# A change to a kernel

A Trainium2 kernel in Tile for eight cores. Each change is traced through the code before it is run; then its result is given, and at the end why.

## The inputs

From the reference program:

~~~python
kernel_name = 'mk_flamingo_gated_d1_seqx_r4_896e5e'
~~~

The reference program's inputs, by name, type and shape, before any split over the cores:

~~~text
x: bfloat16 [32, 256, 256]
ctx_1024: bfloat16 [32, 256, 256]
g_xattn: bfloat16 [1]
g_ffn: bfloat16 [1]
L0_xattn_Wq: bfloat16 [256, 256]
L0_xattn_bq: bfloat16 [256]
L0_xattn_Wk: bfloat16 [256, 256]
L0_xattn_bk: bfloat16 [256]
L0_xattn_Wv: bfloat16 [256, 256]
L0_xattn_bv: bfloat16 [256]
L0_xattn_Wo: bfloat16 [256, 256]
L0_xattn_bo: bfloat16 [256]
L0_ffn_w_gate: bfloat16 [768, 256]
L0_ffn_w_up: bfloat16 [768, 256]
L0_ffn_w_down: bfloat16 [256, 768]
~~~

## The kernel

This version passes the check below.

~~~python
import numpy as np
import ml_dtypes
import concourse.bass as bass
from concourse import mybir
from concourse.kernels.custom_comms.operand import get_peer_info
from concourse.libnrt import PhysicalAddress, logical_to_physical_core_id
F32 = mybir.dt.float32
BF = mybir.dt.bfloat16
I16 = mybir.dt.int16
U16 = mybir.dt.uint16
I8 = mybir.dt.int8
ALU = mybir.AluOpType
ACTF = mybir.ActivationFunctionType
AX = mybir.AxisListType
G8 = [list(range(8))]
W = 178
QMAX = 32767.0
def input_shard_spec():
    c = ("core_a", "core_b", "hbm")
    return {"x": (c, None, None), "ctx_1024": (c, None, None), "L0_ffn_w_gate": (c, None), "L0_ffn_w_up": (c, None), "L0_ffn_w_down": (None, c)}
def _consts():
    bf = ml_dtypes.bfloat16
    p = np.arange(128)
    ident = np.eye(128)
    perm = np.zeros((128, 128))
    perm[p, p ^ 8] = 1.0
    inv = 1.0 / 10000.0 ** (np.arange(0, 16, 2) / 16.0)
    f = np.arange(256)[:, None] * inv[None, :]
    emb = np.concatenate([f, f], -1)
    cos, sin = np.cos(emb).T, np.sin(emb).T
    sin = sin * np.where(np.arange(16) < 8, -1.0, 1.0)[:, None]
    cos, sin = np.tile(cos, (8, 1)), np.tile(sin, (8, 1))
    j = np.arange(W)
    m0 = (np.abs(p[:, None] - j[None]) <= 50)
    m1 = (np.abs(p[:, None] + 50 - j[None]) <= 50)
    mneg = np.where(np.concatenate([m0, m1], 1), 0.0, -240000.0)
    ones = np.zeros((128, 2, 32))
    ones[:, 0, :16] = 1
    ones[:, 1, 16:] = 1
    big = np.concatenate([ident, perm, cos, sin, mneg, ones.reshape(128, 64), m0 * 3.3e38, m1 * 3.3e38], 1).astype(bf)
    me = ((p // 16) % 2 == 0)
    f32 = np.concatenate([ident, np.stack([me, ~me], 1)], 1).astype(np.float32)
    return np.ascontiguousarray(big), np.ascontiguousarray(f32)
def kernel(tc, ins, outs):
    nc = tc.nc
    strict = [0]
    class Ordered:
        def __init__(self, eng):
            self.eng, self.last = eng, None
        def __getattr__(self, k):
            f = getattr(self.eng, k)
            def call(*a, **kw):
                r = f(*a, **kw)
                if strict[0]:
                    if self.last is not None and hasattr(r, "ins"):
                        tc.add_manual_dep(r.ins, self.last.ins.name, mybir.DependencyInfo(mybir.DependencyClass.NoSync, mybir.DependencyReason.DATA), reason="order")
                    if strict[0] == 1:
                        self.last = r
                return r
            return call
    V, S, P, T = Ordered(nc.vector), Ordered(nc.scalar), nc.gpsimd, Ordered(nc.tensor)
    out = outs[0]
    big_np, f32_np = _consts()
    cb_d = nc.inline_tensor(big_np, name="cbig")
    cf_d = nc.inline_tensor(f32_np, name="cf32")
    NB = big_np.shape[1]
    with tc.sbuf_pool(name="c", bufs=1) as cp, tc.sbuf_pool(name="w", bufs=3) as wp, tc.psum_pool(name="ps", bufs=1) as pp:
        n = [0]
        def bigps(dt=F32, cols=1024):
            n[0] += 1
            return pp.tile([128, cols], dt, name=f"b{n[0]}", tag="big", bufs=3)
        def sps(shape, dt=F32):
            n[0] += 1
            return pp.tile(shape, dt, name=f"s{n[0]}", tag="g", bufs=2)
        def after(x, y):
            tc.add_manual_dep(x.ins, y.ins.name, mybir.DependencyInfo(mybir.DependencyClass.NoSync, mybir.DependencyReason.DATA), reason="order")
        table = [None, None]
        def act(o, i, f, **kw):
            r = S.activation(o, i, f, **kw)
            tc.add_manual_dep(r.ins, table[0].ins.name, mybir.DependencyInfo(mybir.DependencyClass.NoSync, mybir.DependencyReason.DATA), reason="act table")
            table[1] = r
            return r
        def load_table(name):
            r = S.preload_act_table_set(name)
            if table[1] is not None:
                tc.add_manual_dep(r.ins, table[1].ins.name, mybir.DependencyInfo(mybir.DependencyClass.NoSync, mybir.DependencyReason.DATA), reason="act table")
            table[0] = r
        g2 = cp.tile([128, 2], BF, name="g2")
        xt = cp.tile([128, 8, 256], BF, name="xt")
        ct = cp.tile([128, 8, 256], BF, name="ct", tag="L2")
        wn = cp.tile([128, 4, 2, 256], BF, name="wn")
        cb = cp.tile([128, NB], BF, name="cb")
        cf = cp.tile([128, 130], F32, name="cf")
        b6 = cp.tile([4, 128], BF, name="b6")
        b2 = cp.tile([2, 128], BF, name="b2")
        bo = cp.tile([128, 256], BF, name="bo")
        wff = cp.tile([128, 704], BF, name="wff")
        def lw(i, k):
            nc.scalar.dma_start(out=wn[:, i], in_=ins["L0_xattn_" + k].rearrange("(c p) f -> p c f", p=128))
        def lx(dst, k, h):
            nc.sync.dma_start(out=dst[:, 4 * h : 4 * h + 4], in_=ins[k][2 * h : 2 * h + 2].rearrange("b (h p) f -> p (b h) f", p=128))
        lx(xt, "x", 0)
        lw(0, "Wk")
        nc.sync.dma_start(out=cb[:, 0:256], in_=cb_d[:, 0:256])
        lw(1, "Wq")
        lx(ct, "ctx_1024", 0)
        for i, k in enumerate(("bk", "bq", "bv")):
            nc.gpsimd.dma_start(out=b6[2 * i : 2 * i + 2, :] if i < 2 else b2[:], in_=ins["L0_xattn_" + k].rearrange("(c p) -> c p", p=128))
        nc.sync.dma_start(out=cb[:, 256:], in_=cb_d[:, 256:])
        lw(2, "Wv")
        nc.sync.dma_start(out=cf[:], in_=cf_d[:, :])
        lx(xt, "x", 1)
        lx(ct, "ctx_1024", 1)
        lw(3, "Wo")
        load_table("natural_log_exp_and_others")
        vp = cp.tile([128, 8, 8, 2, 32], BF, name="vp", tag="L1")
        V.memset(vp[:], 0.0)
        V.memset(wff[96:128, 0:512], 0.0)
        for i, k in enumerate(("g_xattn", "g_ffn")):
            nc.gpsimd.dma_start(out=g2[:, i : i + 1], in_=ins[k][:].partition_broadcast(128))
        nc.gpsimd.dma_start(out=bo[:], in_=ins["L0_xattn_bo"][:].partition_broadcast(128))
        for i, k in enumerate(("w_gate", "w_up")):
            nc.gpsimd.dma_start(out=wff[0:96, i * 256 : i * 256 + 256], in_=ins["L0_ffn_" + k][:, :])
        nc.gpsimd.dma_start(out=wff[:, 512:704].rearrange("p (c f) -> p c f", f=96), in_=ins["L0_ffn_w_down"].rearrange("(c p) f -> p c f", p=128))
        ident, perm = cb[:, 0:128], cb[:, 128:256]
        tab = cb[:, 256:768].rearrange("p (v f) -> p v f", v=2)
        mneg = cb[:, 768 : 768 + 2 * W]
        ones2 = cb[:, 768 + 2 * W : 768 + 2 * W + 64].rearrange("p (a b) -> p a b", a=2)
        mask = cb[:, 832 + 2 * W : 832 + 4 * W]
        identf, me = cf[:, 0:128], cf[:, 128:130]
        onesf = cp.tile([1, 128], F32, name="onesf")
        V.memset(onesf[:], 1.0)
        wT = cp.tile([128, 4, 2, 2, 256], BF, name="wT")
        def wtrans(i, eng):
            nv = 2 if i < 2 else 1
            ps = bigps(BF, 2048)[:, 0 : nv * 512] if nv == 2 else sps([128, 512], BF)[:]
            for v in range(nv):
                for kc in range(2):
                    for oc in range(2):
                        o = v * 512 + kc * 256 + oc * 128
                        T.transpose(ps[:, o : o + 128], wn[:, i, oc, kc * 128 : kc * 128 + 128], perm if v else ident)
            eng(wT[:, i, 0:nv].rearrange("p v k f -> p (v k f)"), ps)
        cT = cp.tile([128, 2, 1024], BF, name="cT", tag="L4")
        xT = cp.tile([128, 2, 1024], BF, name="xT")
        def trans_half(src, dst, h, eng):
            ps = sps([128, 2, 512], BF)
            for kc in range(2):
                for t in range(4):
                    T.transpose(ps[:, kc, t * 128 : t * 128 + 128], src[:, 4 * h + t, kc * 128 : kc * 128 + 128], ident)
            eng(dst[:, :, h * 512 : h * 512 + 512], ps[:])
        half = cp.tile([128, 2], F32, name="half")
        V.memset(half[:], -0.5)
        def ln_tiles(nt):
            n[0] += 1
            return cp.tile([128, nt, 6], F32, name=f"st{n[0]}"), cp.tile([128, nt, 2], F32, name=f"mv{n[0]}"), cp.tile([128, nt], F32, name=f"rs{n[0]}")
        def ln_stats(k, src, t0, tr):
            st, mv, rs = k
            for t in tr:
                V.bn_stats(st[:, t], src[:, t0 + t])
                V.bn_aggr(mv[:, t], st[:, t])
        def ln_rs(k, slow=False):
            st, mv, rs = k
            V.tensor_scalar_add(rs[:], mv[:, :, 1], 1e-5)
            if slow:
                P.tensor_tensor(out=rs[:], in0=rs[:], in1=half[:, 0:2], op=ALU.pow)
            else:
                act(rs[:], rs[:], ACTF.Ln)
                act(rs[:], rs[:], ACTF.Exp, scale=-0.5)
        def ln_out(k, src, dst, t0, tr):
            st, mv, rs = k
            for t in tr:
                V.tensor_scalar(out=dst[:, t0 + t], in0=src[:, t0 + t], scalar1=mv[:, t, 0:1], scalar2=rs[:, t : t + 1], op0=ALU.subtract, op1=ALU.mult)
        def layernorm(src, dst, t0, nt, slow=False):
            k = ln_tiles(nt)
            ln_stats(k, src, t0, range(nt))
            ln_rs(k, slow)
            ln_out(k, src, dst, t0, range(nt))
        xn = cp.tile([128, 8, 256], BF, name="xn", tag="L3")
        strict[0] = 1
        l0, l1 = ln_tiles(4), ln_tiles(4)
        wtrans(0, S.copy)
        ln_stats(l0, xt, 0, range(4))
        ln_rs(l0)
        trans_half(ct, cT, 0, V.tensor_copy)
        bps = sps([128, 4], BF)
        T.transpose(bps[:], b6[:], ident[0:4, 0:4])
        wtrans(1, S.copy)
        bcol = cp.tile([128, 6], BF, name="bcol")
        V.tensor_copy(bcol[:, 0:4], bps[:])
        ln_out(l0, xt, xn, 0, (0,))
        bps2 = sps([128, 8])
        T.matmul(bps2[:, 0:4], lhsT=ident, rhs=bcol[:, 0:4], start=True, stop=True)
        T.matmul(bps2[:, 4:8], lhsT=perm, rhs=bcol[:, 0:4], start=True, stop=True)
        bias = cp.tile([128, 2, 4], F32, name="bias")
        V.tensor_copy(bias[:].rearrange("p a b -> p (a b)"), bps2[:])
        ln_out(l0, xt, xn, 0, (1, 2, 3))
        kqT = cp.tile([128, 2, 2, 1024], BF, name="kqT")
        kT, qT = kqT[:, 0], kqT[:, 1]
        kE = cp.tile([128, 2, 2, 1024], BF, name="kE")
        last_add = [None]
        def qk_mm(i, h, blk, ps=None, vs=(0, 1)):
            src = (cT, xT)[i]
            if ps is None:
                ps = bigps()
            for v in vs:
                for kc in range(2):
                    T.matmul(ps[:, v * 512 : v * 512 + 512], lhsT=wT[:, i, v, kc, blk * 128 : blk * 128 + 128], rhs=src[:, kc, h * 512 : h * 512 + 512], start=kc == 0, stop=kc == 1)
            return ps
        def qk_evac(i, blk, ps):
            n[0] += 1
            tk = wp.tile([128, 2, 2, 2, 256], BF, name=f"tk{n[0]}", tag="A", bufs=3)
            for v in range(2):
                act(tk[:, 1, v], ps[:, v * 512 : v * 512 + 512].rearrange("p (a b) -> p a b", a=2), ACTF.Identity, bias=bias[:, v, i * 2 + blk : i * 2 + blk + 1])
            return tk
        def qk_rope(i, h, blk, tk):
            dst = (kT, qT)[i]
            t, kb = tk[:, 0], tk[:, 1]
            V.tensor_tensor(out=t, in0=kb, in1=tab.unsqueeze(2).to_broadcast([128, 2, 2, 256]), op=ALU.mult)
            qk_sum(i, h, blk, t)
        def qk_sum(i, h, blk, t):
            hs = slice(h * 512, h * 512 + 512)
            d = (kT, qT)[i][:, blk, hs]
            last_add[0] = V.tensor_add(d.rearrange("p (a b) -> p a b", a=2), t[:, 0], t[:, 1])
            if i == 0:
                for par in range(2):
                    (P if h else V).tensor_scalar(out=kE[:, par, blk, hs], in0=d, scalar1=me[:, par : par + 1], scalar2=1.0, op0=ALU.mult, op1=ALU.mult)
        def qk(i, h, blk, on_act):
            ps = qk_mm(i, h, blk)
            qk_rope(i, h, blk, qk_evac(i, blk, ps))
        def vproj(t0):
            ps = sps([128, 2, 256])
            for t in range(2):
                for kc in range(2):
                    T.matmul(ps[:, t], lhsT=cT[:, kc, (t0 + t) * 128 : (t0 + t) * 128 + 128], rhs=wT[:, 2, 0, kc], start=kc == 0, stop=kc == 1)
            p5 = ps[:].rearrange("p t (a b d) -> p t a b d", b=2, d=16)
            for par in range(2):
                V.tensor_copy(vp[:, t0 : t0 + 2, :, par, par * 16 : par * 16 + 16], p5[:, :, :, par])
        oT = cp.tile([128, 2, 1024], BF, name="oT")
        pex = {}
        last_o = [None]
        gd = cp.tile([128, 256], F32, name="gd")
        P.memset(gd[:], 0.0)
        def scores(b, blk):
            for par in range(2):
                tiles = [bigps(), bigps()]
                on_pe = par == 0 or b >= 2
                for rg in range(4 if on_pe else 0):
                    o = (rg % 2) * 512
                    T.matmul(tiles[rg // 2][:, o : o + 2 * W], lhsT=ident, rhs=mneg, start=True, stop=False, skip_group_check=True)
                for kt in range(2):
                    for rg in range(4):
                        o = (rg % 2) * 512 + kt * W
                        T.matmul(
                            tiles[rg // 2][:, o : o + W],
                            lhsT=kE[32 * rg : 32 * rg + 32, par, blk, b * 256 + kt * 128 : b * 256 + kt * 128 + 128],
                            rhs=qT[32 * rg : 32 * rg + 32, blk, b * 256 + kt * 78 : b * 256 + kt * 78 + W],
                            start=not on_pe, stop=kt == 1 or not on_pe, skip_group_check=True,
                        )
                for rp in range(2):
                    n[0] += 1
                    e = wp.tile([128, 1024], BF, name=f"e{n[0]}", tag="E", bufs=10)[:, 0 : 4 * W].rearrange("p (a b) -> p a b", a=2)
                    act(e, tiles[rp][:].rearrange("p (a b) -> p a b", a=2)[:, :, 0 : 2 * W], ACTF.Exp, scale=0.25)
                    if not on_pe:
                        V.tensor_tensor(out=e, in0=e, in1=mask.unsqueeze(1).to_broadcast([128, 2, 2 * W]), op=ALU.min)
                    pex[b, blk, par, rp] = e
        def pvs(b, blk):
            pv = sps([128, 512])
            for par in range(2):
                for kt in range(2):
                    for vd in range(2):
                        for rg in range(4):
                            T.matmul(
                                pv[32 * rg : 32 * rg + 32, vd * 256 + kt * 78 : vd * 256 + kt * 78 + W],
                                lhsT=ones2[:, par] if vd else vp[:, b * 2 + kt, blk * 4 + rg, par],
                                rhs=pex[b, blk, par, rg // 2][:, rg % 2, kt * W : kt * W + W],
                                start=(par == 0 and kt == 0 and vd == 0),
                                stop=(par == 1 and kt == 1 and vd == 1),
                                skip_group_check=True,
                                tile_position=(0, 32 * rg),
                            )
            ln = wp.tile([128, 256], F32, name="ln", bufs=2)
            ri = wp.tile([128, 256], F32, name="ri", bufs=2)
            act(ln[:], pv[:, 256:512], ACTF.Ln)
            act(ri[:], ln[:], ACTF.Exp, scale=-1.0)
            last_o[0] = V.tensor_tensor(out=oT[:, blk, b * 256 : b * 256 + 256], in0=pv[:, 0:256], in1=ri[:], op=ALU.mult)
            P.tensor_tensor(out=ln[:], in0=ln[:], in1=ln[:], op=ALU.mult)
            P.tensor_tensor(out=gd[:], in0=gd[:], in1=ln[:], op=ALU.add)
        xb = cp.tile([128, 8, 256], F32, name="xb")
        tbo = cp.tile([128, 256], F32, name="tbo")
        th = cp.tile([128, 2], F32, name="th")
        x1 = cp.tile([128, 8, 256], F32, name="x1")
        xn2 = cp.tile([128, 8, 256], BF, name="xn2")
        xnT = cp.tile([128, 2, 1024], BF, name="xnT")
        st1 = cp.tile([128, 4], F32, name="st1")
        def oproj_mm(b):
            ps = sps([128, 2, 256])
            for blk in range(2):
                for u in range(2):
                    T.matmul(ps[:, u], lhsT=oT[:, blk, (2 * b + u) * 128 : (2 * b + u) * 128 + 128], rhs=wT[:, 3, 0, blk], start=blk == 0 and u == 0, stop=blk == 1, skip_group_check=True)
            return ps
        def add_x(ps, t, u):
            V.scalar_tensor_tensor(out=x1[:, t + u], in0=ps[:, u], scalar=th[:, 0:1], in1=xb[:, t + u], op0=ALU.mult, op1=ALU.add)
        def oproj(b, slow=False):
            ps = oproj_mm(b)
            for u in range(2):
                add_x(ps, 2 * b, u)
            layernorm(x1, xn2, 2 * b, 2, slow)
        def slow_attention(b, blk):
            fo = oT[:].rearrange("p b f -> p (b f)")
            stage = sqa[:].bitcast(BF)
            ks, qs, vs = stage[:, 0, 0:512].rearrange("p (a f) -> p a f", a=2), stage[:, 0, 512:768], stage[:, 1, 0:512].rearrange("p (t f) -> p t f", t=2)
            S.copy(ks, kE[:].rearrange("p a b f -> p a (b f)")[:, :, bass.ds(blk * 1024 + b * 256, 256)])
            S.copy(qs, qT.rearrange("p b f -> p (b f)")[:, bass.ds(blk * 1024 + b * 256, 256)])
            for kt in range(2):
                S.copy(vs[:, kt], vp[:].rearrange("p t h a f -> p (t h a f)")[:, bass.ds(b * 1024 + blk * 256 + kt * 512, 256)])
            for qt in range(2):
                pv = sps([128, 128])
                for rg in range(4):
                    for par in range(2):
                        r = slice(32 * rg, 32 * rg + 32)
                        ps = sps([128, W])
                        T.matmul(ps[:], lhsT=qs[r, 128 * qt : 128 * qt + 128], rhs=ks[r, par, 78 * qt : 78 * qt + W], start=True, stop=True)
                        n[0] += 1
                        sf = wp.tile([128, 1024], F32, name=f"a{n[0]}", tag="A", bufs=3)
                        ew = wp.tile([128, 1024], BF, name=f"e{n[0]}", tag="E", bufs=10)
                        s = sf[:, 0:W]
                        mx, sm = sf[:, 200:201], sf[:, 201:202]
                        V.scalar_tensor_tensor(out=s, in0=mneg[:, qt * W : qt * W + W], scalar=1e25, in1=ps[:], op0=ALU.mult, op1=ALU.add)
                        V.tensor_reduce(out=mx, in_=s, axis=AX.X, op=ALU.max)
                        S.activation(mx, mx, ACTF.Identity, scale=-0.25)
                        S.activation(s, s, ACTF.Exp, scale=0.25, bias=mx, accum_out=sm)
                        V.reciprocal(sm, sm)
                        P.memset(ew[:, 0:256], 0.0)
                        S.activation(ew[:, 78 * qt : 78 * qt + W], s, ACTF.Identity, scale=sm)
                        pt = bigps(BF, 2048)
                        for kt in range(2):
                            T.transpose(pt[:, kt * 128 : kt * 128 + 128], ew[:, kt * 128 : kt * 128 + 128], ident)
                        S.copy(ew[:, 256:512], pt[:, 0:256])
                        for kt in range(2):
                            T.matmul(
                                pv[r, :],
                                lhsT=vs[:, kt, rg * 64 + par * 32 : rg * 64 + par * 32 + 32],
                                rhs=ew[:, 256 + kt * 128 : 384 + kt * 128],
                                start=(par == 0 and kt == 0),
                                stop=(par == 1 and kt == 1),
                                skip_group_check=True,
                                tile_position=(0, 32 * rg),
                            )
                S.copy(fo[:, bass.ds(blk * 1024 + b * 256 + qt * 128, 128)], pv[:])
        def xmax(b):
            V.tensor_reduce(out=st1[:, b : b + 1], in_=xn2[:, 2 * b : 2 * b + 2].rearrange("p a b -> p (a b)"), axis=AX.X, op=ALU.max, apply_absolute_value=True)
        def xtrans(b, stat=True):
            t = 2 * b
            if stat:
                xmax(b)
            ps = sps([128, 2, 256], BF)
            for u in range(2):
                for kc in range(2):
                    T.transpose(ps[:, kc, u * 128 : u * 128 + 128], xn2[:, t + u, kc * 128 : kc * 128 + 128], ident)
            S.copy(xnT[:, :, b * 256 : b * 256 + 256], ps[:])
        def warm(dm, k):
            for _ in range(k):
                T.matmul(dm[:, 0:512], lhsT=ident, rhs=cb[:, 0:512], start=True, stop=True)
        pk0 = qk_mm(0, 0, 0)
        ek0 = qk_evac(0, 0, pk0)
        ln_stats(l1, xt, 4, (0, 1))
        trans_half(xn, xT, 0, V.tensor_copy)
        pk1 = qk_mm(0, 0, 1, vs=(0,))
        qk_rope(0, 0, 0, ek0)
        pq0 = qk_mm(1, 0, 0)
        qk_mm(0, 0, 1, pk1, (1,))
        wtrans(2, V.tensor_copy)
        eq0 = qk_evac(1, 0, pq0)
        ek1 = qk_evac(0, 1, pk1)
        qk_rope(1, 0, 0, eq0)
        qk_rope(0, 0, 1, ek1)
        pq1 = qk_mm(1, 0, 1)
        eq1 = qk_evac(1, 1, pq1)
        strict[0] = 2
        qk_rope(1, 0, 1, eq1)
        scores(0, 0)
        vproj(0)
        ln_stats(l1, xt, 4, (2, 3))
        ln_rs(l1)
        ln_out(l1, xt, xn, 4, range(4))
        trans_half(ct, cT, 1, V.tensor_copy)
        scores(0, 1)
        vproj(2)
        e2 = cp.tile([128, 2], F32, name="e2")
        r = V.tensor_scalar(out=e2[:], in0=g2[:], scalar1=2.0, scalar2=60.0, op0=ALU.mult, op1=ALU.min)
        tc.add_manual_dep(r.ins, last_add[0].ins.name, mybir.DependencyInfo(mybir.DependencyClass.NoSync, mybir.DependencyReason.DATA), reason="order")
        act(e2[:], e2[:], ACTF.Exp)
        V.tensor_scalar_add(e2[:], e2[:], 1.0)
        V.reciprocal(e2[:], e2[:])
        V.tensor_scalar(out=th[:], in0=e2[:], scalar1=-2.0, scalar2=1.0, op0=ALU.mult, op1=ALU.add)
        pvs(0, 0)
        trans_half(xn, xT, 1, V.tensor_copy)
        qk(0, 1, 0, True)
        scores(1, 0)
        pvs(0, 1)
        wtrans(3, V.tensor_copy)
        bps = sps([128, 2], BF)
        T.transpose(bps[:], b2[:], ident[0:2, 0:2])
        V.tensor_copy(bcol[:, 4:6], bps[:])
        ps = sps([128, 256])
        for kc in range(2):
            T.matmul(ps[:], lhsT=bcol[:, 4 + kc : 5 + kc].to_broadcast([128, 128]), rhs=wT[:, 3, 0, kc], start=kc == 0, stop=kc == 1)
        V.tensor_tensor(out=tbo[:], in0=ps[:], in1=bo[:], op=ALU.add)
        V.tensor_scalar(out=tbo[:], in0=tbo[:], scalar1=th[:, 0:1], scalar2=None, op0=ALU.mult)
        def residual(b):
            P.tensor_tensor(out=xb[:, 2 * b : 2 * b + 2], in0=xt[:, 2 * b : 2 * b + 2], in1=tbo[:].unsqueeze(1).to_broadcast([128, 2, 256]), op=ALU.add)
        residual(0)
        qk(1, 1, 0, True)
        qk(0, 1, 1, True)
        scores(1, 1)
        residual(1)
        pvs(1, 0)
        qk(1, 1, 1, True)
        oproj(0)
        vproj(4)
        scores(2, 0)
        pvs(1, 1)
        residual(2)
        residual(3)
        xtrans(0)
        oproj(1)
        sblk = cp.tile([128, 22], F32, name="sblk")
        sinv = cp.tile([128, 22], F32, name="sinv")
        wq8 = cp.tile([128, 22, 32], I8, name="wq8")
        wdq = cp.tile([128, 704], BF, name="wdq")
        w3 = wff[:].rearrange("p (b k) -> p b k", k=32)
        first = V.tensor_reduce(out=sblk[:], in_=w3, axis=AX.X, op=ALU.max, apply_absolute_value=True)
        V.tensor_scalar(out=sblk[:], in0=sblk[:], scalar1=1.0 / 7.0, scalar2=1e-12, op0=ALU.mult, op1=ALU.max)
        V.reciprocal(sinv[:], sblk[:])
        V.tensor_tensor(out=wq8[:], in0=w3, in1=sinv[:].unsqueeze(2).to_broadcast([128, 22, 32]), op=ALU.mult)
        V.tensor_tensor(out=wdq[:].rearrange("p (b k) -> p b k", k=32), in0=wq8[:], in1=sblk[:].unsqueeze(2).to_broadcast([128, 22, 32]), op=ALU.mult)
        tc.add_manual_dep(first.ins, last_add[0].ins.name, mybir.DependencyInfo(mybir.DependencyClass.NoSync, mybir.DependencyReason.DATA), reason="order")
        vproj(6)
        scores(2, 1)
        pvs(2, 0)
        xtrans(1)
        scores(3, 0)
        pvs(2, 1)
        sgu_w = cp.tile([128, 4, 96], BF, name="sgu_w")
        sd_w = cp.tile([16, 1536], BF, name="sd_w")
        wgu = cp.tile([128, 4, 8, 96], BF, name="wgu")
        wdT = cp.tile([128, 6, 256], BF, name="wdT")
        def send_gu():
            ps = sps([128, 4, 96], BF)
            for i in range(4):
                T.transpose(ps[:, i], wdq[0:96, i * 128 : i * 128 + 128], ident[0:96, 0:96])
            V.tensor_copy(sgu_w[:], ps[:])
            with tc.collective(replica_groups=G8, shared_outs=[wgu[:]], sems=1) as cc:
                inc = cc.remote_dma_broadcast_einops(wgu[:], sgu_w[:], remote_sem=cc.sems[0], repeat="R p a f -> S p a R f")
                cc.wait_inc(cc.sems[0], inc, acquire=[wgu[:]])
        def send_down():
            for hf in range(2):
                ps = bigps(BF, 2048)[0:16, 0:768]
                for c in range(3):
                    for oc in range(2):
                        o = 512 + oc * 96
                        T.transpose(ps[:, c * 256 + oc * 128 : c * 256 + oc * 128 + 128], wdq[:, o : o + 96].rearrange("p (j c) -> p c j", c=6)[:, 3 * hf + c], ident)
                S.copy(sd_w[:, hf * 768 : hf * 768 + 768], ps)
            wd2 = wdT[:].rearrange("p c f -> p (c f)")
            with tc.collective(replica_groups=G8, shared_outs=[wd2], sems=1) as cc:
                inc = cc.remote_dma_broadcast_einops(wd2, sd_w[:], remote_sem=cc.sems[0], repeat="R j f -> S (R j) f")
                cc.wait_inc(cc.sems[0], inc, acquire=[wd2])
        oproj(2)
        scores(3, 1)
        send_gu()
        pvs(3, 0)
        pvs(3, 1)
        strict[0] = 1
        dm = bigps()
        ps = oproj_mm(3)
        kl = ln_tiles(2)
        for u in range(2):
            add_x(ps, 6, u)
        for u in range(2):
            V.bn_stats(kl[0][:, u], x1[:, 6 + u])
        for u in range(2):
            V.bn_aggr(kl[1][:, u], kl[0][:, u])
        xtrans(2, False)
        ln_rs(kl)
        xmax(2)
        warm(dm, 7)
        load_table("exp_and_others")
        for u in range(2):
            V.tensor_scalar(out=xn2[:, 6 + u], in0=x1[:, 6 + u], scalar1=kl[1][:, u, 0:1], scalar2=kl[2][:, u : u + 1], op0=ALU.subtract, op1=ALU.mult)
        xmax(3)
        xtrans(3, False)
        def gsend(loc, k):
            nm = f"gm{n[0]}"
            n[0] += 1
            ev = cp.tile([128, 8, k], F32, name=nm + "e")
            lm = cp.tile([128, k], F32, name=nm + "l")
            with tc.collective(replica_groups=G8, shared_outs=[ev[:]], sems=1) as cc:
                (recv,) = cc.sems
                inc = cc.remote_dma_broadcast_einops(ev[:], loc[:], remote_sem=recv, repeat="R p f -> S p R f")
                cc.wait_inc(recv, inc, acquire=[ev[:]])
            return nm, ev, lm, k
        def gfinish(g, fill=None):
            nm, ev, lm, k = g
            n[0] += 1
            V.tensor_reduce(out=lm[:], in_=ev[:].rearrange("p r k -> p k r"), axis=AX.X, op=ALU.max)
            row = cp.tile([128, k], F32, name=f"{nm}r{n[0]}")
            ps = sps([128, k, 128])
            for i in range(k):
                T.matmul(ps[:, i], lhsT=lm[:, i : i + 1].to_broadcast([128, 128]), rhs=identf, start=True, stop=True)
            if fill is not None:
                fill()
            V.tensor_reduce(out=row[:], in_=ps[:], axis=AX.X, op=ALU.max)
            return row
        tiny = {}
        def sc(nm, dt=F32, k=1):
            if nm not in tiny:
                tiny[nm] = cp.tile([128, k], dt, name=nm)
            return tiny[nm]
        def ts(o, i, s1, s2, op0, op1):
            return V.tensor_scalar(out=o[:], in0=i, scalar1=s1, scalar2=s2, op0=op0, op1=op1)
        def scratch(dt=BF):
            n[0] += 1
            return wp.tile([128, 1024], dt, name=f"e{n[0]}", tag="E", bufs=10)
        def rowmax(src, acc, op=ALU.max):
            ab = scratch()
            return V.tensor_scalar(out=ab[:], in0=src, scalar1=1.0, scalar2=None, op0=ALU.mult, op1=op, accum_out=acc)
        def absval(src):
            ab = scratch()
            V.tensor_scalar(out=ab[:].bitcast(U16), in0=src.bitcast(U16), scalar1=0x7FFF, scalar2=None, op0=ALU.bitwise_and)
            return ab
        def accmax(ab, acc):
            V.tensor_scalar(out=ab[:], in0=ab[:], scalar1=1.0, scalar2=None, op0=ALU.mult, op1=ALU.max, accum_out=acc)
        def absmax(src, acc):
            accmax(absval(src), acc)
        def redmax(st, nm):
            l = sc(nm)
            V.tensor_reduce(out=l[:], in_=st, axis=AX.X, op=ALU.max)
            return l
        xi = cp.tile([128, 2, 1024], I16, name="xi", tag="L2")
        xq = cp.tile([128, 2, 1024], BF, name="xq", tag="L4")
        lx1 = sc("lx1")
        def quant_x(between=False):
            V.tensor_reduce(out=lx1[:], in_=st1[:], axis=AX.X, op=ALU.max)
            g_x = gsend(lx1, 1)
            if between:
                send_down()
                warm(dm, 3)
            gx = gfinish(g_x)
            if between:
                warm(dm, 3)
                strict[0] = 0
            sx, isx = sc("sx"), sc("isx")
            ts(sx, gx[:, 0:1], 1.0 / QMAX, 1e-12, ALU.mult, ALU.max)
            V.reciprocal(isx[:], sx[:])
            prev = None
            for h in range(2):
                hs = slice(h * 512, h * 512 + 512)
                r = V.tensor_scalar(out=xi[:, :, hs], in0=xnT[:, :, hs], scalar1=isx[:], scalar2=None, op0=ALU.mult)
                if prev is not None:
                    after(r, prev)
                prev = V.tensor_copy(xq[:, :, hs], xi[:, :, hs])
        gb = cp.tile([128, 2, 6, 1024], BF, name="gb", tag="L5")
        gq = gb[:, 0].bitcast(I16)
        uq = gb[:, 1].bitcast(I16)
        stm = [cp.tile([128, 6], F32, name=f"stm{i}") for i in range(4)]
        sqa = cp.tile([128, 4, 1024], U16, name="sqa", tag="L7")
        hb = cp.tile([128, 6, 1024], BF, name="hb", tag="L6")
        pb = hb
        hq = hb[:].bitcast(I16)
        def project(i, c):
            ps = bigps()
            for kc in range(2):
                for h in range(2):
                    T.matmul(ps[:, h * 512 : h * 512 + 512], lhsT=wgu[:, i * 2 + kc].rearrange("p r f -> p (r f)").rearrange("p (m c) -> p c m", c=6)[:, c], rhs=xq[:, kc, h * 512 : h * 512 + 512], start=kc == 0, stop=kc == 1)
            S.copy(gb[:, i, c], ps[:])
        ucl = [None]
        def scales(g, nm):
            s, inv, c = sc(nm + "s"), sc(nm + "i"), sc(nm + "c")
            ts(s, g, sc("sx")[:], 1.0 / QMAX, ALU.mult, ALU.mult)
            ts(s, s[:], 1e-12, None, ALU.max, ALU.bypass)
            V.reciprocal(inv[:], s[:])
            ucl[0] = ts(c, inv[:], sc("sx")[:], None, ALU.mult, ALU.bypass)
            return s, c
        def ha_scale(g):
            sh, ish, ch, fh = sc("sh"), sc("ish"), sc("ch"), sc("fh")
            ts(sh, g[:], fh[:], 1.0 / QMAX, ALU.mult, ALU.mult)
            ts(sh, sh[:], 1e-12, None, ALU.max, ALU.bypass)
            V.reciprocal(ish[:], sh[:])
            V.tensor_tensor(out=ch[:], in0=fh[:], in1=ish[:], op=ALU.mult)
        def bigmax(src, acc, absolute=True, op=ALU.max):
            V.tensor_reduce(out=acc, in_=src.rearrange("p c f -> p (c f)"), axis=AX.X, op=op, apply_absolute_value=absolute)
        def gate_stats(slow=False):
            st2 = sc("st2", k=2)
            if slow:
                bigmax(gb[:, 0], st2[:, 0:1], False)
                bigmax(gb[:, 0], st2[:, 1:2], False, ALU.min)
            else:
                V.tensor_reduce(out=st2[:, 0:1], in_=stm[0][:], axis=AX.X, op=ALU.max)
                V.tensor_reduce(out=st2[:, 1:2], in_=stm[2][:], axis=AX.X, op=ALU.min)
            V.tensor_scalar(out=st2[:, 1:2], in0=st2[:, 1:2], scalar1=-1.0, scalar2=None, op0=ALU.mult)
            return gsend(st2, 2)
        gg = [None]
        def gate_scales(g_g, fill=None):
            gmx = sc("gmx")
            gm2 = gg[0] = gfinish(g_g, fill)
            V.tensor_tensor(out=gmx[:], in0=gm2[:, 0:1], in1=gm2[:, 1:2], op=ALU.max)
            sg, cg = scales(gmx[:], "g")
            ts(sc("hsg"), sg[:], 0.5, None, ALU.mult, ALU.bypass)
            ts(sc("fh"), sg[:], 1.0 / 65536.0, None, ALU.mult, ALU.bypass)
        def sigmoid_q(c, hold=None):
            tt = wp.tile([128, 1024], F32, name=f"a{n[0]}", tag="A", bufs=3)
            n[0] += 1
            act(tt[:], gq[:, c], ACTF.Tanh, scale=sc("hsg")[:])
            sq = scratch(U16)[:] if hold is None else hold
            P.tensor_scalar(out=sq, in0=tt[:], scalar1=32768.0, scalar2=32768.0, op0=ALU.mult, op1=ALU.add)
            return sq
        def gquant(c):
            return V.tensor_scalar(out=gq[:, c], in0=gb[:, 0, c], scalar1=sc("gc")[:], scalar2=None, op0=ALU.mult)
        quant_x(True)
        for c in range(6):
            project(0, c)
            rowmax(gb[:, 0, c], stm[0][:, c : c + 1])
            rowmax(gb[:, 0, c], stm[2][:, c : c + 1], ALU.min)
        strict[0] = 1
        g_g = gate_stats()
        ua = {}
        def uabs(c):
            ua[c] = absval(gb[:, 1, c])
        def umax(c):
            accmax(ua[c], stm[1][:, c : c + 1])
        for c in range(5):
            project(1, c)
        uabs(0)
        umax(0)
        def fill():
            project(1, 5)
            uabs(1)
        gate_scales(g_g, fill)
        qp, tp, sp_, hp, df, dd = sc("qp", I16), sc("tp"), sc("sp_", U16), sc("hp"), sc("df"), sc("dd")
        gquant(0)
        ts(qp, gg[0][:, 0:1], sc("gc")[:], None, ALU.mult, ALU.bypass)
        act(tp[:], qp[:], ACTF.Tanh, scale=sc("hsg")[:])
        pre = {0: sigmoid_q(0, sqa[:, 0])}
        gquant(1)
        pre[1] = sigmoid_q(1, sqa[:, 1])
        gquant(2)
        pre[2] = sigmoid_q(2, sqa[:, 2])
        umax(1)
        uabs(2)
        ts(sp_, tp[:], 32768.0, 32768.0, ALU.mult, ALU.add)
        uabs(3)
        V.tensor_tensor(out=hp[:], in0=qp[:], in1=sp_[:], op=ALU.mult)
        gquant(3)
        pre[3] = sigmoid_q(3, sqa[:, 3])
        umax(2)
        ha_scale(hp)
        umax(3)
        gquant(4)
        pre[4] = sigmoid_q(4)
        uabs(4)
        umax(4)
        gquant(5)
        pre[5] = sigmoid_q(5)
        uabs(5)
        umax(5)
        l4 = sc("l4k", k=2)
        V.tensor_reduce(out=l4[:, 1:2], in_=gd[:], axis=AX.X, op=ALU.max)
        V.tensor_reduce(out=l4[:, 0:1], in_=stm[1][:], axis=AX.X, op=ALU.max)
        g_u = gsend(l4, 2)
        gcs = {}
        for c in range(2, 6):
            gcs[c] = scratch()
            act(gcs[c][:], gq[:, c], ACTF.Identity, scale=sc("ch")[:])
        def hraw(c):
            V.tensor_tensor(out=hb[:, c], in0=gq[:, c], in1=pre[c], op=ALU.mult)
        def hquant(c):
            if c < 2:
                V.tensor_scalar(out=hq[:, c], in0=hb[:, c], scalar1=sc("ch")[:], scalar2=None, op0=ALU.mult)
            else:
                V.tensor_tensor(out=hq[:, c], in0=gcs[c][:], in1=pre[c], op=ALU.mult)
        def uquant(c):
            if c in (1, 4):
                act(uq[:, c], gb[:, 1, c], ACTF.Identity, scale=cu[:])
            else:
                P.tensor_scalar(out=uq[:, c], in0=gb[:, 1, c], scalar1=cu[:], scalar2=1.0, op0=ALU.mult, op1=ALU.mult)
        def product(c):
            V.tensor_tensor(out=pb[:, c], in0=hq[:, c], in1=uq[:, c], op=ALU.mult)
        def pabs(c):
            ab = scratch()
            if c in (2, 3):
                V.tensor_scalar(out=ab[:].bitcast(U16), in0=pb[:, c].bitcast(U16), scalar1=0x7FFF, scalar2=None, op0=ALU.bitwise_and)
            else:
                act(ab[:], pb[:, c], ACTF.Abs)
            pa[c] = ab
        def pmax(c):
            accmax(pa[c], stm[3][:, c : c + 1])
        pa = {}
        dm2 = bigps()
        def warm_p(c, k):
            for _ in range(k):
                T.matmul(dm2[:, 0:512], lhsT=ident, rhs=pb[:, c, 0:512], start=True, stop=True)
        hraw(0)
        def fill():
            hraw(1)
            hquant(0)
        gu = gfinish(g_u, fill)
        su, cu = scales(gu[:, 0:1], "u")
        flag = cp.tile([1, 1], mybir.dt.int32, name="flag")
        fs = sc("fs")
        for c in (1, 4, 0, 2, 5, 3):
            uquant(c)
        hquant(1)
        for c in (2, 4, 5, 3):
            hquant(c)
        for o, i, s1, s2, op0, op1 in (
            (df, sc("gs")[:], 0.25, 0.279, ALU.mult, ALU.add),
            (fs, gu[:, 1:2], 5625.0, 2.0, ALU.is_gt, ALU.mult),
            (dd, hp[:], sc("fh")[:], df[:], ALU.mult, ALU.subtract),
            (dd, dd[:], 0.0, 1.0, ALU.is_lt, ALU.mult),
        ):
            P.tensor_scalar(out=o[:], in0=i, scalar1=s1, scalar2=s2, op0=op0, op1=op1)
        P.tensor_tensor(out=fs[:], in0=dd[:], in1=fs[:], op=ALU.add)
        P.tensor_scalar(out=flag[:], in0=fs[0:1, :], scalar1=1.0, scalar2=0.0, op0=ALU.mult, op1=ALU.add)
        for c in (1, 0, 4):
            product(c)
            pabs(c)
            warm_p(c, 3)
        pmax(1)
        product(2)
        pabs(2)
        warm_p(2, 3)
        pmax(0)
        product(5)
        pabs(5)
        warm_p(5, 3)
        product(3)
        pabs(3)
        warm_p(3, 6)
        for c in (4, 2, 3, 5):
            pmax(c)
            for _ in range(2):
                T.matmul(dm2[:, 0:512], lhsT=ident, rhs=pa[c][:, 0:512], start=True, stop=True)
        g_p = gsend(redmax(stm[3][:], "l5"), 1)
        strict[0] = 0
        pid = nc.partition_id(engines=[mybir.EngineType.SP, mybir.EngineType.Activation])
        fv = nc.values_load(flag[0:1, 0:1], min_val=0, max_val=3)
        with tc.If(fv > 0):
            with tc.If(fv > 1):
                with tc.For_i(0, 4) as b:
                    with tc.For_i(0, 2) as blk:
                        slow_attention(b, blk)
                for b in range(4):
                    oproj(b, True)
                    xtrans(b)
                quant_x()
                for c in range(6):
                    project(0, c)
                gate_scales(gate_stats(True))
                for c in range(6):
                    project(1, c)
                bigmax(gb[:, 1], stm[1][:, 0:1])
                gu2 = gsend(stm[1][:, 0:1], 1)
                V.tensor_scalar(out=gq[:], in0=gb[:, 0], scalar1=sc("gc")[:], scalar2=None, op0=ALU.mult)
                scales(gfinish(gu2)[:], "u")
                for c in range(6):
                    uquant(c)
            for c in range(6):
                sq = sigmoid_q(c, sqa[:, c] if c < 4 else None)
                V.tensor_tensor(out=hb[:, c], in0=gq[:, c], in1=sq, op=ALU.mult)
            bigmax(hb[:], stm[2][:, 0:1])
            ha_scale(gfinish(gsend(stm[2][:, 0:1], 1)))
            V.tensor_scalar(out=hq[:], in0=hb[:], scalar1=sc("ch")[:], scalar2=None, op0=ALU.mult)
            V.tensor_tensor(out=pb[:], in0=hq[:], in1=uq[:], op=ALU.mult)
            bigmax(pb[:], stm[3][:, 0:1])
            g_p2 = gsend(stm[3][:, 0:1], 1)
            V.tensor_copy(g_p[1][:], g_p2[1][:])
        for e in (V, S, T):
            e.last = None
        strict[0] = 1
        dm3 = bigps()
        gp = gfinish(g_p, lambda: warm(dm3, 8))
        strict[0] = 0
        fp, so, iso, co, to = sc("fp"), sc("so"), sc("iso"), sc("co"), sc("to")
        V.tensor_tensor(out=fp[:], in0=sc("sh")[:], in1=su[:], op=ALU.mult)
        ts(so, gp[:], fp[:], 1.0 / QMAX, ALU.mult, ALU.mult)
        ts(so, so[:], 1e-12, None, ALU.max, ALU.bypass)
        V.reciprocal(iso[:], so[:])
        V.tensor_tensor(out=co[:], in0=fp[:], in1=iso[:], op=ALU.mult)
        V.tensor_tensor(out=to[:], in0=so[:], in1=th[:, 1:2], op=ALU.mult)
        oi = hb[:].bitcast(I16)
        oq = cp.tile([128, 6, 1024], BF, name="oq", tag="L1")
        res = cp.tile([128, 8, 256], BF, name="res", tag="L3")
        every = cp.tile([128, 16384], BF, name="every", tag="L5")
        pieces = ((0, 1), (1, 1), (2, 2), (4, 2), (6, 2))
        def landing(u, nu):
            return every[:, u * 2048 : (u + nu) * 2048].rearrange("p (r h f) -> p r h f", r=8, h=nu)
        def fquant(u, nu):
            hs = slice(u * 128, (u + nu) * 128)
            if nu == 1:
                V.tensor_scalar(out=oi[:, :, hs], in0=pb[:, :, hs], scalar1=co[:], scalar2=None, op0=ALU.mult)
                V.tensor_copy(oq[:, :, hs], oi[:, :, hs])
                return
            for c in (0, 3):
                V.tensor_scalar(out=oi[:, c : c + 3, hs], in0=pb[:, c : c + 3, hs], scalar1=co[:], scalar2=None, op0=ALU.mult)
            S.copy(oq[:, 0:3, hs], oi[:, 0:3, hs])
            V.tensor_copy(oq[:, 3:6, hs], oi[:, 3:6, hs])
        def down(u):
            ps = sps([128, 256])
            for i, c in enumerate((3, 4, 5, 0, 1, 2)):
                T.matmul(ps[:], lhsT=oq[:, c, u * 128 : u * 128 + 128], rhs=wdT[:, c], start=i == 0, stop=i == 5)
            V.scalar_tensor_tensor(out=res[:, u], in0=ps[:], scalar=to[:], in1=x1[:, u], op0=ALU.mult, op1=ALU.add)
        strict[0] = 1
        fquant(0, 1)
        fquant(1, 1)
        down(0)
        fquant(2, 2)
        down(1)
        strict[0] = 0
        down(2)
        down(3)
        for u in (4, 6):
            fquant(u, 2)
            down(u)
            down(u + 1)
        with tc.collective(replica_groups=G8, shared_outs=[every[:]], sems=5) as cc:
            for arm in tc.SwitchCoreId([mybir.EngineType.Pool], n=256):
                rank = arm.logical % 8
                phys = [PhysicalAddress.from_phys(logical_to_physical_core_id(arm.logical - rank + r, arm.node_id_4), node_id=arm.node_id_4) for r in range(8)]
                if rank:
                    info = get_peer_info(phys[rank], phys[0])
                    for i, (u, nu) in enumerate(pieces):
                        cc.remote_dma(landing(u, nu)[:, rank], res[:, u : u + nu], remote_sem=cc.sems[i], pid=info.peer_pid, routing_id=info.peer_routing_id, dma_engine_mask=info.peer_dma_mask)
                else:
                    cc.wait_entry_barrier(synchronizes=[every[:]])
                    total = sum(get_peer_info(phys[r], phys[0]).peer_dma_mask.bit_count() for r in range(1, 8))
                    for i, (u, nu) in enumerate(pieces):
                        cc.wait_inc(cc.sems[i], total, acquire=[landing(u, nu)])
        with tc.If(pid == 0):
            for u, nu in pieces:
                nc.scalar.dma_start(out=out[u // 2].rearrange("(h p) f -> p h f", p=128)[:, u % 2 : u % 2 + nu], in_=res[:, u : u + nu])
            for u, nu in pieces:
                for h in range(nu):
                    k = u + h
                    nc.sync.dma_start(out=out[:, :, :].rearrange("(r t) (h p) f -> t h p r f", t=4, p=128)[k // 2, k % 2, :, 1:8], in_=landing(u, nu)[:, 1:8, h])
~~~

## The check

Each version is built for the chip and then run in the instruction-level simulator with its race detector on. The run must end, and the outputs must be finite and agree with the reference within bounds. A version can fail by a data race, a semaphore race, a deadlock, NaN or inf, wrong values, a read of memory that it has not written, or a refusal by the build. The simulator fills memory that was never written with NaN and refuses most reads of bytes that still belong to an earlier tile. Tile gives a tile its slot at its first write; tiles of one tag take their slots in the order in which the code first writes them, while other ready work may be reordered; a deadlock over slots is found when the kernel is built.

## Change 1, to the kernel above

~~~diff
--- before.py
+++ after.py
@@ -695,10 +695,6 @@
         def pmax(c):
             accmax(pa[c], stm[3][:, c : c + 1])
         pa = {}
-        dm2 = bigps()
-        def warm_p(c, k):
-            for _ in range(k):
-                T.matmul(dm2[:, 0:512], lhsT=ident, rhs=pb[:, c, 0:512], start=True, stop=True)
         hraw(0)
         def fill():
             hraw(1)
@@ -724,22 +720,16 @@
         for c in (1, 0, 4):
             product(c)
             pabs(c)
-            warm_p(c, 3)
         pmax(1)
         product(2)
         pabs(2)
-        warm_p(2, 3)
         pmax(0)
         product(5)
         pabs(5)
-        warm_p(5, 3)
         product(3)
         pabs(3)
-        warm_p(3, 6)
         for c in (4, 2, 3, 5):
             pmax(c)
-            for _ in range(2):
-                T.matmul(dm2[:, 0:512], lhsT=ident, rhs=pa[c][:, 0:512], start=True, stop=True)
         g_p = gsend(redmax(stm[3][:], "l5"), 1)
         strict[0] = 0
         pid = nc.partition_id(engines=[mybir.EngineType.SP, mybir.EngineType.Activation])
@@ -778,7 +768,10 @@
             e.last = None
         strict[0] = 1
         dm3 = bigps()
-        gp = gfinish(g_p, lambda: warm(dm3, 8))
+        for src, k in [(pb[:, c], 10 if c == 3 else 3) for c in (1, 0, 4, 2, 5, 3)]:
+            for _ in range(k):
+                T.matmul(dm3[:, 0:512], lhsT=ident, rhs=src[:, 0:512], start=True, stop=True)
+        gp = gfinish(g_p, lambda: warm(dm3, 6))
         strict[0] = 0
         fp, so, iso, co, to = sc("fp"), sc("so"), sc("iso"), sc("co"), sc("to")
         V.tensor_tensor(out=fp[:], in0=sc("sh")[:], in1=su[:], op=ALU.mult)
@@ -815,13 +808,14 @@
         down(0)
         fquant(2, 2)
         down(1)
-        strict[0] = 0
+        strict[0] = 2
         down(2)
         down(3)
         for u in (4, 6):
             fquant(u, 2)
             down(u)
             down(u + 1)
+        strict[0] = 0
         with tc.collective(replica_groups=G8, shared_outs=[every[:]], sems=5) as cc:
             for arm in tc.SwitchCoreId([mybir.EngineType.Pool], n=256):
                 rank = arm.logical % 8
~~~

### Trace

1. The diff, hunk by hunk.
 - Hunk 1 removes `dm2 = bigps()` (tag "big", 2 banks) and the helper `warm_p`.
 - Hunk 2 removes the `warm_p(c, ...)` calls after the `pabs` calls, and two matmuls per `c` reading `pa[c][:, 0:512]` (tag "E") after `pmax(c)`.
 - Hunk 3 puts matmuls into `dm3[:, 0:512]` after the `tc.If`, reading `pb[:, c]` for c in (1, 0, 4, 2, 5, 3), and lowers the warm count from 8 to 6.
 - Hunk 4 changes `strict[0] = 0` to 2 around `down(2)` to `down(7)`, and sets 0 before the final collective.

2. Removed names. Does anything still use `dm2` or `warm_p`? The uses were the `warm_p(...)` calls and the `dm2[:, 0:512]` matmuls, all deleted. The later `warm(dm3, ...)` uses the generic helper defined before `pk0`. No dangling name remains, so the build does not stop with a NameError.

3. What waited on the removed matmuls? They wrote only `dm2`, which nothing read. They read `pb` and `pa[c]`. The waits that go with the reads are write-after-read waits: later writers of `pb` (the If body and `fquant`) waited on those reads, and reuse of the "E" slots behind `pa` waited too. With the reads gone, the last readers of `pa[c]` are the `accmax` instructions, which read and write `ab` on V. An "E" slot is therefore released earlier, and no data-carrying reader loses its guard.

4. New loop, run by hand. The list is (pb[:,1],3), (pb[:,0],3), (pb[:,4],3), (pb[:,2],3), (pb[:,5],3), (pb[:,3],10): 25 matmuls. `pb = hb` has shape [128, 6, 1024] BF, so `pb[:, c]` is [128, 1024] and `src[:, 0:512]` is [128, 512] BF. `lhsT=ident` is [128, 128] BF. The output is [128, 512] F32, 2048 bytes, exactly one bank. The Trainium skill's page on PSUM limits a matmul output to one bank, and 512 fp32 is that bank. First trip: c=1, bank 0 of `dm3`, `start=True, stop=True`. Middle trip: c=2, the same bank. Last trip: c=3, tenth repeat, the same bank. Legal throughout.

5. Are the bytes of `pb` written before the read? `product(c)` runs for 1, 0, 4, then 2, 5, 3, so `pb[:, c]` is written over all 1024 columns for every c before the If. When the branch is taken, `V.tensor_tensor(out=pb[:], ...)` rewrites all of it. On both paths each column 0:512 holds written bf16 data under the name `hb`, tag "L6", to which no other tile is assigned. No unwritten or foreign byte is read.

6. Is the read ordered with writers? The product writes come from V, before the If or inside it; the matmul is on TensorE after it. Both go through the same tile `hb`, so the read-after-write wait is generated. Next, `fquant(0, 1)` writes `oi = hb[:].bitcast(I16)`, columns 0:128 of every c, while matmuls may still be reading columns 0:512. `oi` is a view of the same tile, so V's write-after-read wait on TensorE comes from the tracked accesses. This is a genuinely new pair, since earlier readers of `pb` sat before the If; the shared tile closes it.

7. PSUM slots. Tag "big" has three slots of two banks and tag "g" two of one bank: 3·2 + 2·1 = 8 banks, unchanged. `dm3` takes its slot at the first new matmul, instead of in `fill`. Does an older "big" tile fail to release? `dm` was last used by `warm(dm, 3)` in `quant_x(True)`; the `project` tiles are released after `S.copy(gb[:, i, c], ps[:])`; tiles in the If body are evacuated there. `dm2` is gone, so one fewer claimant exists. `dm3` finds a slot.

8. TensorE order in strict 1. `e.last = None` precedes it, so the first new matmul has no manual edge into the If. Each later one names its predecessor. Then `gfinish` issues `lm` matmul, then six `warm` matmuls. Could the chain close a cycle? The 25 matmuls need `pb` and `ident`, both finished earlier; none reads `g_p`'s `ev`. `lm` waits on the V reduction of `ev`, which does not depend on TensorE. The order is acyclic. `row` reads `ps` in tag "g", a different bank from `dm3`, so no bank is shared between V and the warm stream.

9. Python names. The new loop binds `src` and `k` in `kernel`; `c` stays inside the comprehension. Does a later closure read an outer `src` or `k`? `project` uses neither, `fquant` and `down` use their own arguments, and `gfinish` unpacks its own `k`. The output loop assigns `k = u + h` before use. Nothing is captured wrongly.

10. Strict 2 around the tail. In this mode `Ordered` adds an edge to `self.last` but leaves `last` fixed. After `down(1)`, T.last is its sixth matmul, V.last its `scalar_tensor_tensor`, and S.last the `S.copy` of `fquant(2, 2)`. Each instruction of `down(2)`..`down(7)` and `fquant(4, 2)`, `fquant(6, 2)` gets an edge to an earlier instruction of its own engine. All edges point backwards. For tag "g", `down(2)` needs the slot of `down(0)`, released by a V instruction before V.last; `down(3)` needs that of `down(1)`, released by V.last itself. No edge asks V.last to wait on anything newer.

11. Data in the tail. These edges carry no values: `oq` columns are written by `fquant` before the `down` that reads them, with tile-tracked waits. `strict[0] = 0` returns before `cc.remote_dma`, which goes through `cc` rather than the wrappers. Semaphore totals are untouched.

12. Weighing. The change removes and moves dummy PE work whose results nobody reads, and adds same-engine backward edges. The riskiest new access is the read of `pb` after the If beside `fquant`'s write of `oi`; both are views of `hb`, so the wait is generated. The forecast is that the version passes.

Verdict before the run: it passes the check (chance of passing: 91 in 100).

### Result

The version passed the check.

## Why change 1 passed

A near version deadlocked:

~~~text
concourse.bass_interp.DeadlockException: Deadlock detected!
Tile e183_1523 (needed by I-1489, BassTileConditionalBlock from kernel.py::737) is waiting for a slot of tag 'E' of pool 'w' (bufs=10); only 4 of that tag's slots are held (by e176_1446, e177_1450, e178_1454, e179_1457), but this control-flow block can't start until as many are free as its body uses.
If the tiles on a line above must be live at the same time, raise bufs= for their tag or give some of them another tag.
Core 0, ins I-2083, InstMatmult from kernel.py::53 deadlocked waiting for instruction I-2073, InstTensorTensor from kernel.py::53 to complete in instruction I-2083
[cut]
~~~

From that version to this one:

~~~diff
--- before.py
+++ after.py
@@ -769,5 +769,5 @@
         strict[0] = 1
         dm3 = bigps()
-        for src, k in [(pb[:, c], 3) for c in (1, 0, 4, 2, 5, 3)] + [(pa[c], 2) for c in (4, 2, 3, 5)]:
+        for src, k in [(pb[:, c], 10 if c == 3 else 3) for c in (1, 0, 4, 2, 5, 3)]:
             for _ in range(k):
                 T.matmul(dm3[:, 0:512], lhsT=ident, rhs=src[:, 0:512], start=True, stop=True)
~~~

The place most likely to break is the hold that the moved matmuls put on tiles across `tc.If(fv > 0)`. The new loop after the block reads only `pb[:, c]` and the constant `ident`, a view of the `cp` tile `cb`. `pb` is `hb`, a single `cp` tile under tag "L6", so it occupies no rotating slot. With the `dm2` matmuls gone, the last reader of each `pa[c]` is `accmax` in `pmax(c)`, before the block, so all "E" scratches are free when the block starts.

The near version read `(pa[c], 2) for c in (4, 2, 3, 5)` after the block. Its message says the block cannot start until as many "E" slots are free as its body uses, and names four held tiles, e176 to e179. By the counter `n` these are the `pabs` scratches of c = 4, 2, 5, 3. The needed e183 counts out to the first `ew` in `slow_attention`, whose body writes 2·4·2 = 16 such tiles over `bufs=10`, so it likely wants all ten while six are free. The four are released only by matmuls behind the block: a cycle. The slot rule comes from the message. `10 if c == 3` replaces the eight matmuls on `pa` (4·2) with seven extra on `pb[:, 3]`, so the loop goes from 26 matmuls to 25. `dm3` is first written after the block, so it holds no "big" slot across it.

On a chip. No chip run of this version is shown, and a pass in the simulator leaves that open.

The trace in hindsight. Step 3 came nearest: it shows that the last readers of `pa[c]` are the `accmax` instructions. The trace never asked which slots the block needs free; step 12 instead ranked `pb` beside `fquant` as riskiest.

Step 6, "earlier readers of `pb` sat before the If", is false: `bigmax(pb[:], ...)` reads it inside the block and `fquant` after it. Nor is the pair new, since step 3 itself has `fquant` waiting on the old TensorE reads of `pb`. The matmuls cannot still be reading at `fquant(0, 1)` either: it needs `co`, which comes from `gp` and so from the `lm` matmul ordered behind all 25. Step 8, "does not depend on TensorE", is false on both paths: `ev` holds maxima of `pb`, which is made from `project` matmuls and from scales that `gfinish` matmuls produced; it still depends on none of the 25 new ones. The recounted 25 matmuls and 8 banks hold. The pass settles in the simulator the doubts about name capture and the strict 2 edges.

To carry over. When work is moved from before a Tile conditional block to after it, check whether its operands are rotating-pool tiles written before the block, and whether the block's body needs slots of that same tag.
